# A change to a kernel

A Trainium2 kernel in raw Bass. Each change is traced through the code before it is run; then its result is given, and at the end why.

## The inputs

The reference program's inputs, by name, type and shape:

~~~text
x: float32 [12500, 128]
src: int32 [400000]
dst: int32 [400000]
edge_attr_64: float32 [400000, 64]
L0_gnn_W: float32 [128, 128]
L0_gnn_a_left: float32 [16, 8]
L0_gnn_a_right: float32 [16, 8]
L0_gnn_bias: float32 [128]
L1_gnn_Wq: float32 [128, 128]
L1_gnn_bq: float32 [128]
L1_gnn_Wk: float32 [128, 128]
L1_gnn_bk: float32 [128]
L1_gnn_Wv: float32 [128, 128]
L1_gnn_bv: float32 [128]
L1_gnn_We: float32 [64, 128]
L1_gnn_Wskip: float32 [128, 128]
L1_gnn_bskip: float32 [128]
L1_gnn_g1: float32 [128]
L1_gnn_b1: float32 [128]
L1_gnn_g2: float32 [128]
L1_gnn_b2: float32 [128]
L1_gnn_Wf1: float32 [128, 512]
L1_gnn_bf1: float32 [512]
L1_gnn_Wf2: float32 [512, 128]
L1_gnn_bf2: float32 [128]
~~~

## The kernel

This version passes the check below. Parts that the changes do not touch are left out, as marked.

~~~python
from contextlib import ExitStack
import concourse.bass as bass
from concourse import mybir
F32 = mybir.dt.float32
BF16 = mybir.dt.bfloat16
I32 = mybir.dt.int32
WORDS = 4
ALU = mybir.AluOpType
ACT = mybir.ActivationFunctionType
AX = mybir.AxisListType
P = 128
NODES, EDGES, D, H, ED, FF = 12500, 400000, 128, 8, 64, 512
# ... lines 13 to 19 left out
NPAD = BLOCKS * P
FLAG_TILES = 25
HC = C + 1
ROW0 = H * HC + H
AGG = H * HC
# ... lines 25 to 30 left out
PARTS = 3
FAR = 2.0 ** 100
NBLK = 3
EPS_LN = 1e-5
assert UNITS % RING == 0 and BLOCKS % NBLK == 0
def has(j, d, total):
    return 0 <= j + d < total if isinstance(j, int) else True
def staggered(eng, lead, lag, step, total=UNITS, ring=RING, head=0):
    head = head or ring
    for s in range(-lead, head):
        step(s, s % ring)
    with eng.Fori(head, total - 2 * ring + 1, ring) as base:
        for p in range(ring):
            step(base + p, p)
    for s in range(total - ring, total + lag):
        step(s, s % ring)
def laps(j, p, ring, n):
    if isinstance(j, int):
        return n * (j // ring + 1)
    return (j - p) * (n // ring) + n if n % ring == 0 else ((j - p) * n) // ring + n
def over_ring(eng, total, ring, step):
    for p in range(ring):
        step(p, p)
    with eng.Fori(ring, total - 2 * ring + 1, ring) as base:
        for p in range(ring):
            step(base + p, p)
    for p in range(ring):
        step(total - ring + p, p)
def gate(eng, passed):
    eng.sem_inc(passed, 1)
class Store:
    def __init__(self, nc, ctx, whole):
        self.nc, self.ctx, self.whole, self.counted = nc, ctx, whole, []
    def sb(self, name, shape, dt=F32):
        return self.ctx.enter_context(self.nc.sbuf_tensor(name, shape, dt))
    def ps(self, name, shape, dt=F32):
        return self.ctx.enter_context(self.nc.psum_tensor(name, shape, dt))
    def sem(self, name):
        self.counted.append(self.ctx.enter_context(self.nc.semaphore(name)))
        return self.counted[-1]
    def dma_sem(self, name):
        return self.whole.enter_context(self.nc.semaphore(name))
    def ring_sems(self, name, n):
        return [self.dma_sem(f"{name}{i}") for i in range(n)]
    def over(self):
        with self.nc.Block() as block:
            @block.sync
            def _(sp):
                for sem in self.counted:
                    sp.sem_clear(sem)
class Names:
    pass
def constants(nc, st, k):
# ... lines 84 to 90 left out
    with nc.Block() as block:
        @block.gpsimd
        def _(pool):
            nc.gpsimd.iota(iota_i[:, :], pattern=[[1, P]], base=0, channel_multiplier=0).then_inc(iota_s, 1)
            nc.gpsimd.iota(part_i[:, :], pattern=[[0, 1]], base=0, channel_multiplier=1).then_inc(iota_s, 1)
            nc.gpsimd.iota(unit_i[:, :], pattern=[[1, UNITS]], base=0, channel_multiplier=0).then_inc(iota_s, 1)
        @block.vector
        def _(dve):
# ... lines 99 to 111 left out
        def _(sp):
            n = 0
            for dst, src in k.loads:
                sp.dma_start(dst, src).then_inc(k.loaded, 16)
                n += 16
            sp.wait_ge(k.loaded, n)
def unit_tables(nc, st, k, a):
# ... lines 119 to 131 left out
    step = st.sem("u_step")
# ... lines 133 to 135 left out
    with nc.Block() as block:
        @block.sync
        def _(sp):
            sp.dma_start(last_i[:, :], a["last_dst"].to_broadcast([BLOCKS, GROUPS])).then_inc(last_in, 16)
        @block.vector
        def _(dve):
# ... lines 142 to 174 left out
        def _(pe):
            pe.wait_ge(begun_s, 1)
            for i in range(2):
                nc.tensor.matmul(pb[i][:, :], k.ones[0:BLOCKS, :], begun[:, i * half:(i + 1) * half],
                                 start=True, stop=True).then_inc(counted, 1)
            pe.wait_ge(met_s, 1)
            for i in range(2):
                nc.tensor.matmul(pm[i][:, :], k.ones[0:BLOCKS, :], met[:, i * (GPAD // 2):(i + 1) * (GPAD // 2)],
                                 start=True, stop=True).then_inc(counted, 1)
class RunFlags:
# ... lines 185 to 201 left out
    def on_vector(self, dve):
        nc = self.nc
        dve.wait_ge(self.come, 32)
        nc.vector.tensor_tensor(self.flag[:, :], self.here[:, :], self.prev[:, :], ALU.not_equal).then_inc(self.made, 1)
        dve.wait_ge(self.made, 1)
        nc.vector.tensor_scalar(self.neg[:, :], self.flag[:, :], -3.0e38, None, ALU.mult).then_inc(self.made, 1)
class NodeCodes:
# ... lines 209 to 217 left out
    def on_vector(self, dve):
# ... lines 219 to 235 left out
    def on_scalar(self, act):
        act.wait_ge(self.made, 12)
        act.dma_start(self.to.rearrange("b r c -> b (r c)"), self.rows[:, :, :, :].rearrange("b r a c -> b (r a c)")).then_inc(self.out, 16)
class EdgeCodes:
# ... lines 240 to 256 left out
    def on_vector(self, dve):
# ... lines 258 to 274 left out
    def on_scalar(self, act):
# ... lines 276 to 288 left out
    def stored(self, act):
        act.wait_ge(self.out, 16 * EDGE_ROWS)
class Split:
    def __init__(self, nc, st, name, shape):
        self.nc = nc
        self.left = [st.sb(f"{name}_left{i}", shape) for i in range(2)]
        self.part_done = [st.sem(f"{name}_part{i}") for i in range(2)]
        self.left_done = [st.sem(f"{name}_leftd{i}") for i in range(2)]
    def on_vector(self, dve, j, value, part, done):
        nc = self.nc
        for i in range(PARTS):
            last = nc.vector.tensor_copy(part(i), value)
            if i == PARTS - 1:
                last.then_inc(done, 1)
                return
            last.then_inc(self.part_done[i], 1)
            dve.wait_ge(self.part_done[i], j + 1)
            left = self.left[i]
            nc.vector.tensor_tensor(left[tuple(slice(None) for _ in left.shape)], value, part(i), ALU.subtract).then_inc(self.left_done[i], 1)
            dve.wait_ge(self.left_done[i], j + 1)
            value = left[tuple(slice(None) for _ in left.shape)]
def project0(nc, st, k, a, table0, tgt0, neg_rows, node_codes):
# ... lines 311 to 316 left out
    split = Split(nc, st, "p_split", [P, 3, H])
    pw = st.ps("p_pw", [P, 2 * H])
    pp = [st.ps(f"p_pp{i}", [P, 3, D + 2 * H]) for i in range(NBLK)]
    w_ready, w_mm = st.sem("p_w_ready"), st.sem("p_w_mm")
    x_in = st.ring_sems("p_x_in", NBLK)
    mm_done, res_done, copied = st.sem("p_mm_done"), st.sem("p_res_done"), st.sem("p_copied")
    ones_set = st.sem("p_ones_set")
    stored = st.ring_sems("p_stored", NBLK)
    steps = BLOCKS // 3
# ... lines 326 to 328 left out
    with nc.Block() as block:
        @block.sync
        def _(sp):
            def step(j, p):
                if has(j, -NBLK, steps):
                    sp.wait_ge(mm_done, j - NBLK + 1)
                sp.dma_start(xt[:, p, :], xs[bass.ds(j, 1), :, :].rearrange("o p c -> (o p) c")).then_inc(x_in[p], 16)
            over_ring(sp, steps, NBLK, step)
        @block.gpsimd
        def _(pool):
            flags.on_pool(pool)
        @block.tensor
        def _(pe):
            nc.tensor.matmul(pw[:, :], k.w0t[:, :], k.att0[:, :], start=True, stop=True).then_inc(w_mm, 1)
            pe.wait_ge(w_ready, 2)
            def step(j, p):
                if has(j, -NBLK, steps):
                    pe.wait_ge(res_done, j - NBLK + 1)
                pe.wait_ge(x_in[p], laps(j, p, NBLK, 16))
                for b in range(3):
                    last = nc.tensor.matmul(pp[p][:, b, :], xt[:, p, b * P:(b + 1) * P], wcat[:, :], start=True, stop=True)
                last.then_inc(mm_done, 1)
            over_ring(pe, steps, NBLK, step)
        @block.vector
        def _(dve):
            nc.vector.tensor_copy(wcat[:, 0:D], k.w0[:, :]).then_inc(w_ready, 1)
            dve.wait_ge(w_mm, 1)
# ... lines 356 to 361 left out
            def step(j, p):
                if has(j, -NBLK, steps):
                    dve.wait_ge(stored[p], laps(j - NBLK, p, NBLK, 32))
                dve.wait_ge(mm_done, j + 1)
                for b in range(3):
                    nc.vector.tensor_copy(res[:, p, b, 0:AGG].rearrange("p (h c) -> p h c", c=HC)[:, :, 0:C],
                                          pp[p][:, b, 0:D].rearrange("p (h c) -> p h c", c=C)).then_inc(copied, 1)
                nc.vector.tensor_copy(res[:, p, :, AGG:], pp[p][:, :, D:D + H]).then_inc(copied, 1)
                split.on_vector(dve, j, pp[p][:, :, D + H:], lambda i: parts[:, p, :, i, :], res_done)
            over_ring(dve, steps, NBLK, step)
        @block.scalar
        def _(act):
            nodes.on_scalar(act)
            def step(j, p):
                act.wait_ge(res_done, j + 1)
                act.wait_ge(copied, 4 * j + 4)
                act.dma_start(t0[bass.ds(j, 1), :, :, :].rearrange("o p b c -> (o p) b c"), res[:, p, :, :]).then_inc(stored[p], 16)
                act.dma_start(t1[bass.ds(j, 1), :, :, :].rearrange("o p b c -> (o p) b c"), parts[:, p, :, :, :].rearrange("p b i h -> p b (i h)")).then_inc(stored[p], 16)
            over_ring(act, steps, NBLK, step)
            for p in range(NBLK):
                act.wait_ge(stored[p], laps(steps - NBLK + p, p, NBLK, 32))
            act.wait_ge(nodes.out, 16)
def rows_of(table, b):
    return table.rearrange("(b p) c -> b p c", p=P)[bass.ds(b, 1), :, :].rearrange("o p c -> (o p) c")
def layer_buffers(nc, st, u, name, sum_banks):
# ... lines 387 to 395 left out
    u.p_sum = [st.ps(f"{name}_p_sum{i}", [P, H, HC]) for i in range(sum_banks)]
    u.cols_in = st.ring_sems(name + "_cols_in", RING)
    u.stored = st.ring_sems(name + "_stored", RING)
# ... lines 399 to 401 left out
    u.acc_done, u.sp_passed = st.sem(name + "_acc_done"), st.sem(name + "_sp_passed")
def unit_registers(nc, sp, k, regs, j):
    sp.load(regs, k.ureg[0:1, bass.ds(j, 1), :].rearrange("a o c -> a (o c)"))
    return (sp.snap(regs[0], min_val=0, max_val=GROUPS - 1), sp.snap(regs[1], min_val=0, max_val=BLOCKS - 1),
            sp.snap(regs[2], min_val=0, max_val=BLOCKS - 1))
def store_sums(nc, sp, u, j, p, blk, agg):
    sp.wait_ge(u.acc_done, j + 1)
    gate(sp, u.sp_passed)
    if has(j, -1, UNITS):
        q = (p - 1) % RING
        sp.wait_ge(u.stored[q], laps(j - 1, q, RING, 16))
        gate(sp, u.sp_passed)
    sp.dma_start(rows_of(agg, blk), u.acc[:, p, :, :].rearrange("p h c -> p (h c)")).then_inc(u.stored[p], 16)
def store_last_sums(nc, sp, k, u, agg):
# ... lines 416 to 418 left out
    for p in range(RING):
        sp.wait_ge(u.stored[p], laps(UNITS - RING + p, p, RING, 16))
def load_targets(nc, sp, a, u, j, p, grp):
    if has(j, -RING, UNITS):
        sp.wait_ge(u.rel_done, j - RING + 1)
        gate(sp, u.sp_passed)
    sp.dma_start(u.cols[:, p, :], a["dst_cols"][bass.ds(grp, 1), :, :].rearrange("o p c -> (o p) c")).then_inc(u.cols_in[p], 16)
class Gather:
    def __init__(self, nc, st, k, a, name, table, width):
# ... lines 428 to 432 left out
        self.gathered = st.ring_sems(name + "_gathered", RING)
        self.indexed, self.landed, self.passed = (st.sem(name + n) for n in ("_indexed", "_landed", "_pool_passed"))
        self.loaded, self.free = (nc.gpsimd.alloc_register(name + n) for n in ("_loaded", "_free"))
# ... lines 436 to 441 left out
    def on_pool(self, pool, units_read):
# ... lines 443 to 445 left out
        def step(g, p):
            slot, half, before = p % RING, p // RING, (p - 1) % RING
            if slot == 0:
                pool.wait_ge(self.indexed, laps(g, 0, RING, RING) // RING if isinstance(g, int) else g // RING + 1)
                gate(pool, self.passed)
            if has(g, -RING, GPAD):
                pool.wait_ge(units_read, pool.snap(self.free, min_val=1, max_val=UNITS))
                gate(pool, self.passed)
            for t in range(TILES):
# ... lines 455 to 458 left out
                if t == 0 and has(g, 1 - RING, GPAD):
                    pool.load(self.loaded, self.k.free_at[0:1, bass.ds(g + 1, 1)])
                    pool.reg_alu(self.free, self.loaded, 1, ALU.max)
            if has(g, -1, GPAD):
                pool.wait_ge(self.gathered[before], laps(g - 1, before, RING, 16 * TILES))
                gate(pool, self.landed)
            if slot == 0 and has(g, RING, GPAD):
                self.copy_index(g + RING, 1 - half)
        over_ring(pool, GPAD, PACK, step)
# ... lines 468 to 475 left out
    def wait_landed(self, dve):
        dve.wait_ge(self.landed, dve.snap(self.need, min_val=1, max_val=GROUPS))
        gate(dve, self.passed)
def unit_scalars(nc, act, k, u, j, p, last_use):
    if has(j, -RING, UNITS):
        act.wait_ge(last_use, j - RING + 1)
    nc.scalar.copy(u.unit[:, p, :], k.ucol[:, bass.ds(j, 1), :].rearrange("p o c -> p (o c)")).then_inc(u.ucol_in, 1)
def place_edges(nc, dve, u, j, p):
    dve.wait_ge(u.cols_in[p], laps(j, p, RING, 16))
    dve.wait_ge(u.ucol_in, j + 1)
    nc.vector.tensor_scalar(u.rel[:, p, :], u.cols[:, p, :], u.unit[:, p, 0:1], None, ALU.subtract).then_inc(u.rel_done, 1)
# ... lines 487 to 492 left out
        last = nc.vector.tensor_scalar(u.hot[:, p, t, :], k.iota_b[:, :], u.rel[:, p, t:t + 1], None, ALU.is_equal)
    last.then_inc(u.hot_done, 1)
def copy_hot(nc, act, u, j, p):
# ... lines 496 to 498 left out
    nc.scalar.copy(u.hot_f[:, p, :, :], u.hot[:, p, :, :]).then_inc(u.hot_f_done, 1)
# ... lines 500 to 504 left out
        last = nc.tensor.transpose(u.p_hot[:, t, :], u.hot[:, p, t, :], k.ident_b[:, :])
    last.then_inc(u.hot_mm, 1)
def copy_hot_t(nc, act, u, j, p, last_use):
# ... lines 508 to 510 left out
    nc.scalar.copy(u.hot_t[:, p, :, :], u.p_hot[:, :, :]).then_inc(u.hot_t_done, 1)
# ... lines 512 to 518 left out
        last = nc.tensor.matmul(u.p_sum[p % banks][:, :, :].rearrange("p h c -> p (h c)"), u.hot_f[:, p, t, :],
                                u.wgt[:, p, t, :, :].rearrange("p h c -> p (h c)"), start=(t == 0), stop=(t == TILES - 1))
    last.then_inc(u.sum_mm, 1)
def gat_layer(nc, st, k, a, table0, tgt0, agg0, edge_codes):
    u = Names()
    layer_buffers(nc, st, u, "g", 2)
    tblk = st.sb("g_tblk", [P, RING, PARTS, H], BF16)
    score = st.sb("g_score", [P, RING, TILES * H])
    leak = st.sb("g_leak", [P, RING, TILES, H])
    p_tgt = [st.ps(f"g_p_tgt{i}", [P, TILES, H]) for i in range(2)]
    p_w = [st.ps(f"g_p_w{i}", [P, TILES, H]) for i in range(2)]
    tblk_in = st.ring_sems("g_tblk_in", RING)
# ... lines 531 to 536 left out
    with nc.Block() as block:
        @block.sync
        def _(sp):
            def step(j, p):
                grp, blk, old = unit_registers(nc, sp, k, regs, j)
                load_targets(nc, sp, a, u, j, p, grp)
                if has(j, -RING, UNITS):
                    sp.wait_ge(tgt_mm, j - RING + 1)
                    gate(sp, u.sp_passed)
                sp.dma_start(tblk[:, p, :, :].rearrange("p i h -> p (i h)"), rows_of(tgt0, blk)).then_inc(tblk_in[p], 16)
                if has(j, -RING, UNITS):
                    store_sums(nc, sp, u, j - RING, p, old, agg0)
            gather.load(sp)
            over_ring(sp, UNITS, RING, step)
            store_last_sums(nc, sp, k, u, agg0)
        @block.gpsimd
        def _(pool):
            gather.on_pool(pool, u.wgt_done)
        @block.vector
        def _(dve):
            codes.on_vector(dve)
            nc.vector.memset(u.acc[:, RING - 1, :, :], 0.0).then_inc(zeroed, 1)
            dve.wait_ge(zeroed, 1)
            def step(s, p):
                if has(s, 3, UNITS):
                    place_edges(nc, dve, u, s + 3, (p + 3) % RING)
                if has(s, 1, UNITS):
# ... lines 564 to 568 left out
                    nc.vector.tensor_tensor(score[:, q, :].rearrange("p (t h) -> p t h", h=H), here, p_tgt[q % 2][:, :, :], ALU.add).then_inc(score_done, 1)
                if has(s, -1, UNITS):
                    j, q = s - 1, (p - 1) % RING
                    dve.wait_ge(u.sum_mm, j + 1)
                    if has(j, -RING, UNITS):
                        dve.wait_ge(u.stored[q], laps(j - RING, q, RING, 16))
                    if has(j, -1, UNITS):
                        dve.wait_ge(u.acc_done, j)
                    nc.vector.scalar_tensor_tensor(
                        out=u.acc[:, q, :, :].rearrange("p h c -> p (h c)"), in0=u.acc[:, (q - 1) % RING, :, :].rearrange("p h c -> p (h c)"),
                        scalar=u.unit[:, q, 1:2], in1=u.p_sum[q % 2][:, :, :].rearrange("p h c -> p (h c)"),
                        op0=ALU.mult, op1=ALU.add).then_inc(u.acc_done, 1)
                if has(s, 3, UNITS):
                    make_hot(nc, dve, k, u, s + 3, (p + 3) % RING)
                if has(s, 1, UNITS):
                    j, q = s + 1, (p + 1) % RING
                    dve.wait_ge(score_done, j + 1)
                    nc.vector.scalar_tensor_tensor(
                        out=leak[:, q, :, :].rearrange("p t h -> p (t h)"), in0=score[:, q, :], scalar=0.2,
                        in1=score[:, q, :], op0=ALU.mult, op1=ALU.max).then_inc(leak_done, 1)
                if has(s, 0, UNITS):
# ... lines 590 to 593 left out
                    nc.vector.tensor_tensor(
                        u.wgt[:, p, :, :, :], rows[:, bass.ds(slot, 1), :, 0:AGG].rearrange("p o t (h c) -> p (o t) h c", h=H),
                        p_w[p % 2][:, :, :].unsqueeze(3).to_broadcast([P, TILES, H, HC]), ALU.mult).then_inc(u.wgt_done, 1)
                if has(s, 1, UNITS):
                    dve.reg_mov(last_slot, gather.at)
            staggered(dve, 3, 1, step)
        @block.scalar
        def _(act):
            codes.load(act)
            codes.on_scalar(act)
            def step(s, p):
                if has(s, 4, UNITS):
                    unit_scalars(nc, act, k, u, s + 4, (p + 4) % RING, u.acc_done)
                if has(s, 3, UNITS):
                    copy_hot(nc, act, u, s + 3, (p + 3) % RING)
                    copy_hot_t(nc, act, u, s + 3, (p + 3) % RING, tgt_mm)
                if has(s, 1, UNITS):
                    j, q = s + 1, (p + 1) % RING
                    act.wait_ge(leak_done, j + 1)
                    if has(j, -2, UNITS):
                        act.wait_ge(u.wgt_done, j - 1)
                    nc.scalar.activation(p_w[q % 2][:, :, :], leak[:, q, :, :], ACT.Exp).then_inc(u.exp_done, 1)
            staggered(act, 4, 0, step)
            codes.stored(act)
        @block.tensor
        def _(pe):
            def step(s, p):
                if has(s, 2, UNITS):
                    j, q = s + 2, (p + 2) % RING
                    pe.wait_ge(u.hot_t_done, j + 1)
                    pe.wait_ge(tblk_in[q], laps(j, q, RING, 16))
                    if has(j, -2, UNITS):
                        pe.wait_ge(score_done, j - 1)
                    for t in range(TILES):
                        for i in range(PARTS):
                            last = nc.tensor.matmul(p_tgt[q % 2][:, t, :], u.hot_t[:, q, t, :], tblk[:, q, i, :],
                                                    start=(i == 0), stop=(i == PARTS - 1))
                    last.then_inc(tgt_mm, 1)
                if has(s, 3, UNITS):
                    transpose_hot(nc, pe, k, u, s + 3, (p + 3) % RING)
                if has(s, 0, UNITS):
                    sum_edges(nc, pe, u, s, p)
            staggered(pe, 3, 0, step)
def step_rows(table, j):
    return table.rearrange("(s b p) c -> s p b c", b=NBLK, p=P)[bass.ds(j, 1), :, :, :].rearrange("o p b c -> (o p) b c")
class LayerNorm:
    def __init__(self, nc, st, name):
        self.nc = nc
        self.stats = st.sb(name + "_stats", [P, NBLK, 6])
        self.mv = st.sb(name + "_mv", [P, NBLK, 2])
        self.std = st.sb(name + "_std", [P, NBLK])
        self.rstd = st.sb(name + "_rstd", [P, NBLK])
        self.stats_done, self.mv_done = st.sem(name + "_stats_done"), st.sem(name + "_mv_done")
        self.passed = st.sem(name + "_passed")
        self.std_done, self.rstd_done = st.sem(name + "_std_done"), st.sem(name + "_rstd_done")
    def moments(self, dve, j, y):
        nc = self.nc
        for b in range(NBLK):
            last = nc.vector.bn_stats(self.stats[:, b, :], y[:, b, :])
        last.then_inc(self.stats_done, 1)
        dve.wait_ge(self.stats_done, j + 1)
        gate(dve, self.passed)
        for b in range(NBLK):
            last = nc.vector.bn_aggr(self.mv[:, b, :], self.stats[:, b, :])
        last.then_inc(self.mv_done, 1)
    def normalize(self, dve, j, y, out, done):
        nc = self.nc
        dve.wait_ge(self.std_done, j + 1)
        nc.vector.reciprocal(self.rstd[:, :], self.std[:, :]).then_inc(self.rstd_done, 1)
        dve.wait_ge(self.rstd_done, j + 1)
        for b in range(NBLK):
            last = nc.vector.tensor_scalar(out[:, b, :], y[:, b, :], self.mv[:, b, 0:1], self.rstd[:, b:b + 1],
                                           ALU.subtract, ALU.mult)
        last.then_inc(done, 1)
    def on_scalar(self, act, k, j):
        act.wait_ge(self.mv_done, j + 1)
        self.nc.scalar.activation(self.std[:, :], self.mv[:, :, 1], ACT.Sqrt, bias=k.eps[:, 0:1]).then_inc(self.std_done, 1)
# ... lines 671 to 781 stand in the diff
    u.acc = st.sb("e_acc", [P, RING, H, HC])
    hot_f = st.sb("e_hot_f", [P, RING, TILES, P])
    hot_t = st.sb("e_hot_t", [P, RING, TILES, P], BF16)
    last_hot = st.sb("e_last_hot", [P, RING, TILES, P], BF16)
    wgt = st.sb("e_wgt", [P, RING, TILES, H, HC])
    ke = st.sb("e_ke", [P, 2, TILES, D])
    ve = st.sb("e_ve", [P, 4, TILES, H, HC])
    attr = st.sb("e_attr", [2 * ED, RING, TILES // 2, P])
    code = st.sb("e_code", [P, RING, TILES * P], BF16)
    node_code = st.sb("e_node_code", [P, RING, 2, P], BF16)
    neg = st.sb("e_neg", [TILES * H, RING, P])
    qblk = st.sb("e_qblk", [P, RING, PARTS, D], BF16)
    prod = st.sb("e_prod", [P, TILES * H, C])
    logit = st.sb("e_logit", [P, RING, TILES, H])
    runmax = st.sb("e_runmax", [TILES * H, 2, P])
    high = st.sb("e_high", [P, 2, TILES, H], BF16)
    low = st.sb("e_low", [P, 2, TILES, H], BF16)
    far = st.sb("e_far", [P, H], BF16)
    one_row = st.sb("e_one_row", [P, P], BF16)
    less_far = st.sb("e_less_far", [P, TILES * H], BF16)
    newmax = st.sb("e_newmax", [P, 2, H])
    top = st.sb("e_top", [P, 2, H])
    top_high = st.sb("e_top_high", [P, 2, H], BF16)
    top_low = st.sb("e_top_low", [P, 2, H], BF16)
    drop = st.sb("e_drop", [P, 2, H])
    scale = st.sb("e_scale", [P, 2, H])
    shifted = st.sb("e_shifted", [P, 2, TILES, H])
    scaled = st.sb("e_scaled", [P, H, HC])
    p_x = st.ps("e_p_x", [P, TILES, P])
    p_y = st.ps("e_p_y", [P, TILES, P])
    p_e_wide = st.ps("e_p_e", [P, TILES, 2 * D])
    p_e = p_e_wide[:, :, 0:D]
    p_q = st.ps("e_p_q", [P, TILES, D])
    p_both = st.ps("e_p_sum", [P, 512])
    p_sum = p_both[:, 0:AGG]
    p_w = p_both[:, AGG:AGG + TILES * H].rearrange("p (t h) -> p t h", t=TILES)
    p_turn = st.ps("e_p_turn", [P, 512])
    p_lt = p_turn[0:TILES * H, 0:P]
    p_top = p_turn[:, P:P + TILES * H].rearrange("p (t h) -> p t h", t=TILES)
    p_max = st.ps("e_p_max", [P, 512])
    p_run_flat = p_max[:, 0:TILES * H]
    p_run = p_run_flat.rearrange("p (t h) -> p t h", t=TILES)
    p_node = p_max[:, TILES * H:2 * TILES * H].rearrange("p (t h) -> p t h", t=TILES)
    u.stored = st.ring_sems("e_stored", RING)
    e_in = st.ring_sems("e_e_in", RING)
    code_in = st.ring_sems("e_code_in", RING)
    blk_in = st.ring_sems("e_blk_in", RING)
    u.ucol_in, u.acc_done, u.sp_passed = (st.sem("e_" + n) for n in ("ucol_in", "acc_done", "sp_passed"))
    hot_t_mm, hot_t_done, last_hot_mm, last_hot_done, hot_mm, hot_f_done = (
        st.sem("e_" + n) for n in ("hot_t_mm", "hot_t_done", "last_hot_mm", "last_hot_done", "hot_mm", "hot_f_done"))
# ... lines 832 to 839 left out
    gather = Gather(nc, st, k, a, "e", kv_table, 2 * D)
    GROUP_TILES = edge_codes.rearrange("(g t) r e -> g r t e", t=TILES)
    GROUP_NEG = neg_rows.rearrange("(g t) h e -> g (t h) e", t=TILES)
    with nc.Block() as block:
        @block.sync
        def _(sp):
# ... lines 846 to 849 left out
            def step(j, p):
                grp = sp.snap(regs[3 * p], min_val=0, max_val=GROUPS - 1)
                blk = sp.snap(regs[3 * p + 1], min_val=0, max_val=BLOCKS - 1)
                if has(j, -RING, UNITS):
                    sp.wait_ge(hot_mm, j - RING + 1)
                    gate(sp, u.sp_passed)
                    sp.wait_ge(last_hot_mm, j - RING + 1)
                    gate(sp, u.sp_passed)
                    sp.wait_ge(hot_t_mm, j - RING + 1)
                    gate(sp, u.sp_passed)
# ... lines 860 to 863 left out
                if has(j, -RING, UNITS):
                    sp.wait_ge(e_mm, j - RING + 1)
                    gate(sp, u.sp_passed)
                sp.dma_start(attr[:, p, :, :].rearrange("p b e -> p (b e)"), a["attr_t"][bass.ds(grp, 1), :, :].rearrange("o p c -> (o p) c")).then_inc(e_in[p], 16)
                if has(j, -RING, UNITS):
                    sp.wait_ge(q_mm, j - RING + 1)
                    gate(sp, u.sp_passed)
                sp.dma_start(qblk[:, p, :, :].rearrange("p i c -> p (i c)"), rows_of(q_table, blk)).then_inc(blk_in[p], 16)
                if has(j, -RING, UNITS):
                    sp.wait_ge(run_done, j - RING + 1)
                    gate(sp, u.sp_passed)
# ... lines 875 to 889 left out
        @block.gpsimd
        def _(pool):
            gather.on_pool(pool, ve_done)
        @block.vector
        def _(dve):
# ... lines 895 to 907 left out
            gate(dve, code_ready)
            def step(s, p):
# ... lines 910 to 914 left out
                if has(s, -1, UNITS):
# ... lines 916 to 918 left out
                    nc.vector.tensor_tensor(scaled[:, :, :], u.acc[:, (p - 2) % RING, :, :],
                                            scale[:, c, :].unsqueeze(2).to_broadcast([P, H, HC]), ALU.mult).then_inc(scaled_done, 1)
                if has(s, 0, UNITS):
                    dve.wait_ge(u.ucol_in, s + 1)
                    dve.wait_ge(newmax_done, s + 1)
                    nc.vector.scalar_tensor_tensor(out=top[:, b, :], in0=top[:, c, :], scalar=u.unit[:, p, 2:3], in1=newmax[:, b, :],
                                                   op0=ALU.add, op1=ALU.max).then_inc(top_done, 1)
                if has(s, 1, UNITS):
                    dve.wait_ge(blk_in[n], laps(s + 1, n, RING, 32))
                    dve.wait_ge(lt_mm, s + 2)
                    nc.vector.tensor_tensor_scan(runmax[:, c, :], neg[:, n, :], p_lt, -3.0e38, ALU.add, ALU.max).then_inc(run_done, 1)
                if has(s, 0, UNITS):
                    dve.wait_ge(top_done, s + 1)
                    nc.vector.tensor_tensor(drop[:, b, :], top[:, c, :], top[:, b, :], ALU.subtract).then_inc(drop_done, 1)
                if has(s, 3, UNITS):
# ... lines 934 to 936 left out
                    nc.vector.tensor_tensor(ke[:, c, :, :], here[:, :, 0:D], p_e[:, :, :], ALU.add).then_inc(ke_done, 1)
                if has(s, 0, UNITS):
                    dve.wait_ge(top_high_done, s + 1)
                    nc.vector.tensor_tensor(top_low[:, b, :], top[:, b, :], top_high[:, b, :], ALU.subtract).then_inc(top_low_done, 1)
                if has(s, 3, UNITS):
                    if has(s, -1, UNITS):
                        dve.wait_ge(wgt_done, s)
                    nc.vector.tensor_tensor(ve[:, (p + 3) % 4, :, :, 0:C], here[:, :, D:].rearrange("p t (h c) -> p t h c", h=H),
                                            p_e[:, :, :].rearrange("p t (h c) -> p t h c", h=H), ALU.add).then_inc(ve_done, 1)
                if has(s, 2, UNITS):
                    dve.wait_ge(ke_done, s + 3)
                    dve.wait_ge(q_mm, s + 3)
                    nc.vector.tensor_tensor(prod[:, :, :].rearrange("p (t h) c -> p t (h c)", t=TILES), ke[:, b, :, :], p_q[:, :, :], ALU.mult).then_inc(prod_done, 1)
                if has(s, 4, UNITS):
                    gather.advance(dve, s + 4, n4)
                if has(s, 0, UNITS):
                    dve.wait_ge(top_mm, s + 1)
                    nc.vector.tensor_tensor(shifted[:, b, :, :], logit[:, p, :, :], p_top, ALU.subtract).then_inc(shifted_done, 1)
                if has(s, 1, UNITS):
                    dve.wait_ge(high_done, s + 2)
                    nc.vector.tensor_tensor(low[:, c, :, :], p_run, high[:, c, :, :], ALU.subtract).then_inc(low_done, 1)
                if has(s, 2, UNITS):
                    dve.wait_ge(prod_done, s + 3)
                    nc.vector.tensor_reduce(out=logit[:, n2, :, :].rearrange("p t h -> p (t h)"), in_=prod[:, :, :], op=ALU.add, axis=AX.X).then_inc(logit_done, 1)
                if has(s, 0, UNITS):
                    dve.wait_ge(exp_done, s + 1)
                    nc.vector.tensor_tensor(
                        wgt[:, p, :, :, :], ve[:, p % 4, :, :, :], p_w.unsqueeze(3).to_broadcast([P, TILES, H, HC]), ALU.mult).then_inc(wgt_done, 1)
            staggered(dve, 4, 1, step)
        @block.scalar
        def _(act):
            one = k.ones[:, 0:1]
            def step(s, p):
                b = p % 2
                c, n3, n4 = 1 - b, (p + 3) % RING, (p + 4) % RING
                if has(s, 0, UNITS):
# ... lines 973 to 975 left out
                    nc.scalar.copy(top_high[:, b, :], top[:, b, :]).then_inc(top_high_done, 1)
# ... lines 977 to 979 left out
                    nc.scalar.activation(scale[:, b, :], drop[:, b, :], ACT.Exp, bias=u.unit[:, p, 2:3]).then_inc(scale_done, 1)
                if has(s, -1, UNITS):
                    q = (p - 1) % RING
                    if has(s, -1 - RING, UNITS):
                        act.wait_ge(u.stored[q], laps(s - 1 - RING, q, RING, 16))
                    act.wait_ge(sum_mm, s)
                    nc.scalar.copy(u.acc[:, q, :, :].rearrange("p h c -> p (h c)"), p_sum).then_inc(u.acc_done, 1)
                if has(s, 1, UNITS):
# ... lines 988 to 991 left out
                    nc.scalar.copy(high[:, c, :, :], p_run).then_inc(high_done, 1)
                if has(s, 0, UNITS):
# ... lines 994 to 997 left out
                    nc.scalar.activation(p_w, shifted[:, b, :, :], ACT.Exp).then_inc(exp_done, 1)
                if has(s, 4, UNITS):
# ... lines 1000 to 1003 left out
                    nc.scalar.activation(hot_t[:, n4, :, :], p_x[:, :, :], ACT.Relu, bias=one).then_inc(hot_t_done, 1)
                if has(s, 3, UNITS):
# ... lines 1006 to 1008 left out
                    nc.scalar.activation(hot_f[:, n3, :, :], p_y[:, :, :], ACT.Relu, bias=one).then_inc(hot_f_done, 1)
# ... lines 1010 to 1012 left out
                    nc.scalar.activation(last_hot[:, n3, :, :], p_x[:, :, :], ACT.Relu, bias=one).then_inc(last_hot_done, 1)
            staggered(act, 4, 1, step)
        @block.tensor
        def _(pe):
            pe.wait_ge(zeroed, 6)
            pe.wait_ge(code_ready, 3)
            def step(s, p):
                b = p % 2
                c, n, n2, n3, n4 = 1 - b, (p + 1) % RING, (p + 2) % RING, (p + 3) % RING, (p + 4) % RING
                if has(s, -1, UNITS):
# ... lines 1023 to 1028 left out
                    nc.tensor.matmul(p_sum, k.ident[:, :], scaled[:, :, :].rearrange("p h c -> p (h c)"), start=False, stop=True).then_inc(sum_mm, 1)
                if has(s, 1, UNITS):
# ... lines 1031 to 1034 left out
                    gate(pe, pe_passed)
                    nc.tensor.transpose(p_run_flat, runmax[:, c, :], k.ident[0:TILES * H, 0:TILES * H]).then_inc(run_mm, 1)
# ... lines 1037 to 1044 left out
                if has(s, 4, UNITS):
# ... lines 1046 to 1049 left out
                    pe.wait_ge(code_in[n4], laps(s + 4, n4, RING, 32))
                    nc.tensor.matmul(p_x[:, :, :].rearrange("p t e -> p (t e)"), node_code[:, n4, 0, :], code[:, n4, :], start=True, stop=True).then_inc(hot_t_mm, 1)
                    pe.wait_ge(e_in[n4], laps(s + 4, n4, RING, 16))
# ... lines 1053 to 1071 left out
                if has(s, 3, UNITS):
                    pe.wait_ge(code_in[n3], laps(s + 3, n3, RING, 32))
# ... lines 1074 to 1085 left out
                if has(s, 2, UNITS):
# ... lines 1087 to 1091 left out
                    nc.tensor.transpose(p_lt, logit[:, n2, :, :].rearrange("p t h -> p (t h)"), k.ident[:, :]).then_inc(lt_mm, 1)
                if has(s, 3, UNITS):
                    pe.wait_ge(blk_in[n3], laps(s + 3, n3, RING, 32))
# ... lines 1095 to 1101 left out
def finish(nc, st, k, agg1, node1, out):
# ... lines 1103 to 1115 left out
    xb = st.sb("z_xb", [P, NBLK, D])
# ... lines 1117 to 1120 left out
    stats = [st.sb(f"z_stats{i}", [P, NBLK, 6]) for i in range(3)]
    mv = st.sb("z_mv", [P, 3 * NBLK, 2])
    std = st.sb("z_std", [P, 3 * NBLK])
    rstd = st.sb("z_rstd", [P, 3 * NBLK])
    p_t = st.ps("z_p_t", [P, NBLK * P])
# ... lines 1126 to 1128 left out
    loaded_a = st.ring_sems("z_loaded_a", NBLK)
    loaded_x = st.ring_sems("z_loaded_x", NBLK)
    stored = st.ring_sems("z_stored", NBLK)
    den_done, rec_done, conv_done, y1_done, t1_done, hb_done = (st.sem("z_" + n) for n in ("den_done", "rec_done", "conv_done", "y1_done", "t1_done", "hb_done"))
    t_mm, ht_done, f_mm, act_done, o_mm = (st.sem("z_" + n) for n in ("t_mm", "ht_done", "f_mm", "act_done", "o_mm"))
    y2_done, t2_done, xb_done, y3_done, res_done = (st.sem("z_" + n) for n in ("y2_done", "t2_done", "xb_done", "y3_done", "res_done"))
    stats1_done, stats2_done, stats3_done, mv_done, std_done, rstd_done = (
        st.sem("z_" + n) for n in ("stats1_done", "stats2_done", "stats3_done", "mv_done", "std_done", "rstd_done"))
    passed, ready = st.sem("z_passed"), st.sem("z_ready")
    steps = BLOCKS // NBLK
# ... lines 1139 to 1145 left out
    with nc.Block() as block:
        @block.sync
        def _(sp):
            def step(j, p):
                if has(j, -NBLK, steps):
                    sp.wait_ge(y1_done, j - NBLK + 1)
                sp.dma_start(agg[:, p, :, :, :].rearrange("p b h c -> p b (h c)"), step_rows(agg1, j)).then_inc(loaded_a[p], 16)
                sp.dma_start(skip[:, p, :, :], half_rows(0, j)).then_inc(loaded_a[p], 16)
                if has(j, -NBLK, steps):
                    sp.wait_ge(xb_done, j - NBLK + 1)
                    gate(sp, passed)
                sp.dma_start(x1[:, p, :, :], half_rows(1, j)).then_inc(loaded_x[p], 16)
            sp.dma_start(less_bf2[:, :], k.bf2_col).then_inc(row_in, 16)
            over_ring(sp, steps, NBLK, step)
        @block.vector
        def _(dve):
# ... lines 1162 to 1166 left out
            def moments(y, i, count, stats_done):
                for b in range(NBLK):
                    last = nc.vector.bn_stats(stats[i][:, b, :], y[:, b, :])
                last.then_inc(stats_done, 1)
                dve.wait_ge(stats_done, count)
                gate(dve, passed)
                for b in range(NBLK):
                    last = nc.vector.bn_aggr(mv[:, i * NBLK + b, :], stats[i][:, b, :])
                return last
# ... lines 1176 to 1243 left out
        def _(pe):
# ... lines 1245 to 1267 left out
        def _(act):
# ... lines 1269 to 1288 left out
        def _(pool):
            def step(j, p):
                pool.wait_ge(res_done, j + 1)
                pool.dma_start(step_rows(out, j), res[:, p, :, :]).then_inc(stored[p], 16)
            over_ring(pool, steps, NBLK, step)
            for p in range(NBLK):
                pool.wait_ge(stored[p], laps(steps - NBLK + p, p, NBLK, 16))
def build(nc, a, out):
    def scratch(name, shape):
        return nc.dram_tensor(name, shape, F32, kind="Internal").ap()
    table0 = scratch("table0", [NPAD, ROW0])
    tgt0 = nc.dram_tensor("tgt0", [NPAD, PARTS * H], BF16, kind="Internal").ap()
    q_table = nc.dram_tensor("q_table", [NPAD, PARTS * D], BF16, kind="Internal").ap()
    agg0 = scratch("agg0", [NPAD, AGG])
    kv_table = scratch("kv_table", [NPAD, 2 * D])
    node1 = scratch("node1", [NPAD, NODE1])
# ... lines 1305 to 1309 left out
        st = Store(nc, ctx, ctx)
        k = Names()
        k.iota, k.ident, k.ones = st.sb("k_iota", [P, P]), st.sb("k_ident", [P, P]), st.sb("k_ones", [P, P])
        k.iota_b, k.ident_b = st.sb("k_iota_b", [P, P], BF16), st.sb("k_ident_b", [P, P], BF16)
        k.eps, k.part, k.block_start = st.sb("k_eps", [P, 1]), st.sb("k_part", [P, 1]), st.sb("k_block_start", [P, 1])
# ... lines 1315 to 1319 left out
        k.bias0 = st.sb("k_bias0", [P, D])
        k.wcat1, k.bcat1, k.we = st.sb("k_wcat1", [P, 4 * D]), st.sb("k_bcat1", [P, 4 * D]), st.sb("k_we", [2 * ED, 2 * D])
# ... lines 1322 to 1325 left out
        k.loaded = st.dma_sem("k_loaded")
# ... lines 1327 to 1397 left out
~~~

## The check

Each version is built for the chip and then run in the instruction-level simulator with its race detector on. The run must end, and the outputs must be finite and agree with the reference within bounds. A version can fail by a data race, a semaphore race, a deadlock, NaN or inf, wrong values, a read of memory that it has not written, or a refusal by the build. The simulator fills memory that was never written with NaN and refuses most reads of bytes that still belong to an earlier tile.

## Change 1, to the kernel above

~~~diff
--- before.py
+++ after.py
@@ -671,111 +671,187 @@
 def middle(nc, st, k, a, agg0, kv_table, q_table, node1):
     agg = st.sb("m_agg", [P, NBLK, NBLK, H, HC])
     xin = st.sb("m_xin", [P, NBLK, NBLK, D])
+    xb = st.sb("m_xb", [P, NBLK, NBLK, D])
     den = st.sb("m_den", [P, NBLK, H])
     rec = st.sb("m_rec", [P, NBLK, H])
     att = st.sb("m_att", [P, NBLK, D])
-    attb = st.sb("m_attb", [P, NBLK, D])
-    y = st.sb("m_y", [P, NBLK, D])
+    y = st.sb("m_y", [P, NBLK, NBLK, D])
+    stats = st.sb("m_stats", [P, NBLK, 6])
+    mv = st.sb("m_mv", [P, NBLK, NBLK, 2])
+    std = st.sb("m_std", [P, NBLK])
+    rstd = st.sb("m_rstd", [P, NBLK, NBLK])
+    shift = st.sb("m_shift", [P, NBLK, NBLK])
     x1t = st.sb("m_x1t", [P, NBLK, P])
+    x1b = st.sb("m_x1b", [P, NBLK, NBLK, D])
     node = st.sb("m_node", [P, NBLK, NBLK, NODE1])
     kv = st.sb("m_kv", [P, NBLK, NBLK, 2 * D])
+    q = st.sb("m_q", [P, NBLK, D])
+    left = [st.sb(f"m_left{i}", [P, NBLK, D]) for i in range(2)]
+    qparts = st.sb("m_qparts", [P, NBLK, NBLK, PARTS, D], BF16)
     p_t = st.ps("m_p_t", [P, NBLK, P])
-    p_w = [st.ps(f"m_p_w{b}", [P, 4 * D]) for b in range(NBLK)]
-    qparts = st.sb("m_qparts", [P, NBLK, NBLK, PARTS, D], BF16)
-    q = st.sb("m_q", [P, NBLK, D])
-    split = Split(nc, st, "m_split", [P, NBLK, D])
-    q_done = st.sem("m_q_done")
-    ln = LayerNorm(nc, st, "m_ln")
+    p_w = st.ps("m_p_w", [P, NBLK, 4 * D])
     loaded = st.ring_sems("m_loaded", NBLK)
-    stored = st.ring_sems("m_stored", NBLK)
-    scaled, den_done, rec_done = st.sem("m_scaled"), st.sem("m_den_done"), st.sem("m_rec_done")
-    att_done, attb_done, y_done = st.sem("m_att_done"), st.sem("m_attb_done"), st.sem("m_y_done")
-    x1_done, t_mm, x1t_done = st.sem("m_x1_done"), st.sem("m_t_mm"), st.sem("m_x1t_done")
-    w_mm, split_done, node_done = st.sem("m_w_mm"), st.sem("m_split_done"), st.sem("m_node_done")
+    stored_n = st.ring_sems("m_stored_n", NBLK)
+    stored_q = st.ring_sems("m_stored_q", NBLK)
+    scaled, passed, sp_passed = st.sem("m_scaled"), st.sem("m_passed"), st.sem("m_sp_passed")
+    xb_done, den_done, rec_done, att_done, y_done = (st.sem("m_" + n) for n in ("xb_done", "den_done", "rec_done", "att_done", "y_done"))
+    stats_done, mv_done, std_done, rstd_done, shift_done = (
+        st.sem("m_" + n) for n in ("stats_done", "mv_done", "std_done", "rstd_done", "shift_done"))
+    x1_done, x1b_done, t_mm, x1t_done, w_mm = (st.sem("m_" + n) for n in ("x1_done", "x1b_done", "t_mm", "x1t_done", "w_mm"))
+    kv_done, node_done, q_done, left_done, part_done = (st.sem("m_" + n) for n in ("kv_done", "node_done", "q_done", "left_done", "part_done"))
     steps = BLOCKS // NBLK
+    def over_blocks(row):
+        return row.unsqueeze(1).to_broadcast([P, NBLK, D])
     with nc.Block() as block:
         @block.sync
         def _(sp):
             def step(j, p):
                 if has(j, -NBLK, steps):
                     sp.wait_ge(y_done, j - NBLK + 1)
+                    gate(sp, sp_passed)
                 sp.dma_start(agg[:, p, :, :, :].rearrange("p b h c -> p b (h c)"), step_rows(agg0, j)).then_inc(loaded[p], 16)
                 sp.dma_start(xin[:, p, :, :], step_rows(a["x_rows"], j)).then_inc(loaded[p], 16)
+                if has(j, -2, steps):
+                    o = (p - 2) % NBLK
+                    sp.wait_ge(part_done, PARTS * (j - 1))
+                    gate(sp, sp_passed)
+                    sp.dma_start(step_rows(q_table, j - 2), qparts[:, o, :, :, :].rearrange("p b i c -> p b (i c)")).then_inc(stored_q[o], 16)
             over_ring(sp, steps, NBLK, step)
+            for j in range(steps - 2, steps):
+                sp.wait_ge(part_done, PARTS * (j + 1))
+                gate(sp, sp_passed)
+                sp.dma_start(step_rows(q_table, j), qparts[:, j % NBLK, :, :, :].rearrange("p b i c -> p b (i c)")).then_inc(stored_q[j % NBLK], 16)
+            for p in range(NBLK):
+                sp.wait_ge(stored_q[p], laps(steps - NBLK + p, p, NBLK, 16))
+        @block.gpsimd
+        def _(pool):
+            def step(s, p):
+                if has(s, 2, steps):
+                    n = (p + 2) % NBLK
+                    pool.wait_ge(loaded[n], laps(s + 2, n, NBLK, 32))
+                    if has(s, -1, steps):
+                        pool.wait_ge(y_done, s)
+                    nc.gpsimd.tensor_tensor(xb[:, n, :, :], xin[:, n, :, :], over_blocks(k.bias0[:, :]), ALU.add).then_inc(xb_done, 1)
+                if has(s, 0, steps):
+                    o = p
+                    pool.wait_ge(x1_done, s + 1)
+                    if has(s, -NBLK, steps):
+                        pool.wait_ge(node_done, s - NBLK + 1)
+                    nc.gpsimd.tensor_tensor(x1b[:, p, :, :], node[:, o, :, D:], over_blocks(k.bcat1[:, 3 * D:]), ALU.add).then_inc(x1b_done, 1)
+                if has(s, -1, steps):
+                    o = (p - 1) % NBLK
+                    pool.wait_ge(kv_done, s)
+                    gate(pool, passed)
+                    pool.dma_start(step_rows(kv_table, s - 1), kv[:, o, :, :]).then_inc(stored_n[o], 16)
+                    pool.wait_ge(node_done, s)
+                    gate(pool, passed)
+                    pool.dma_start(step_rows(node1, s - 1), node[:, o, :, :]).then_inc(stored_n[o], 16)
+            staggered(pool, 2, 1, step, steps, NBLK)
+            for p in range(NBLK):
+                pool.wait_ge(stored_n[p], laps(steps - NBLK + p, p, NBLK, 32))
         @block.vector
         def _(dve):
             nc.vector.tensor_scalar(k.wcat1[:, 0:D], k.wcat1[:, 0:D], float(C) ** -0.5, None, ALU.mult).then_inc(scaled, 1)
             nc.vector.tensor_scalar(k.bcat1[:, 0:D], k.bcat1[:, 0:D], float(C) ** -0.5, None, ALU.mult).then_inc(scaled, 1)
             dve.wait_ge(scaled, 2)
             def step(s, p):
-                j, n = s + 1, (p + 1) % NBLK
+                j, n, o = s + 1, (p + 1) % NBLK, p
                 if has(s, 1, steps):
                     dve.wait_ge(loaded[n], laps(j, n, NBLK, 32))
                     nc.vector.tensor_scalar(den[:, :, :], agg[:, n, :, :, C], 1e-16, None, ALU.add).then_inc(den_done, 1)
+                if has(s, 0, steps):
+                    dve.wait_ge(w_mm, s + 1)
+                    nc.vector.tensor_tensor(q[:, :, :], p_w[:, :, 0:D], over_blocks(k.bcat1[:, 0:D]), ALU.add).then_inc(q_done, 1)
+                if has(s, 1, steps):
                     dve.wait_ge(den_done, j + 1)
                     nc.vector.reciprocal(rec[:, :, :], den[:, :, :]).then_inc(rec_done, 1)
+                if has(s, 0, steps):
+                    if has(s, -NBLK, steps):
+                        dve.wait_ge(stored_n[o], laps(s - NBLK, o, NBLK, 32))
+                    nc.vector.tensor_tensor(kv[:, o, :, :], p_w[:, :, D:3 * D],
+                                            k.bcat1[:, D:3 * D].unsqueeze(1).to_broadcast([P, NBLK, 2 * D]), ALU.add).then_inc(kv_done, 1)
+                if has(s, 1, steps):
                     dve.wait_ge(rec_done, j + 1)
                     nc.vector.tensor_tensor(att[:, :, :].rearrange("p b (h c) -> p b h c", h=H), agg[:, n, :, :, 0:C],
                                             rec[:, :, :].unsqueeze(3).to_broadcast([P, NBLK, H, C]), ALU.mult).then_inc(att_done, 1)
+                if has(s, 0, steps):
+                    dve.wait_ge(part_done, PARTS * s + 1)
+                    nc.vector.tensor_tensor(left[0][:, :, :], q[:, :, :], qparts[:, o, :, 0, :], ALU.subtract).then_inc(left_done, 1)
+                if has(s, 1, steps):
                     dve.wait_ge(att_done, j + 1)
-                    nc.vector.tensor_tensor(attb[:, :, :], att[:, :, :], k.bias0[:, :].unsqueeze(1).to_broadcast([P, NBLK, D]), ALU.add).then_inc(attb_done, 1)
-                    dve.wait_ge(attb_done, j + 1)
-                    nc.vector.tensor_tensor(y[:, :, :], attb[:, :, :], xin[:, n, :, :], ALU.add).then_inc(y_done, 1)
+                    dve.wait_ge(xb_done, j + 1)
+                    if has(s, -2, steps):
+                        dve.wait_ge(x1_done, s - 1)
+                    nc.vector.tensor_tensor(y[:, n, :, :], att[:, :, :], xb[:, n, :, :], ALU.add).then_inc(y_done, 1)
+                if has(s, 0, steps):
+                    dve.wait_ge(x1b_done, s + 1)
+                    nc.vector.tensor_tensor(node[:, o, :, 0:D], p_w[:, :, 3 * D:], x1b[:, o, :, :], ALU.add).then_inc(node_done, 1)
+                if has(s, 1, steps):
                     dve.wait_ge(y_done, j + 1)
-                    ln.moments(dve, j, y[:, :, :])
+                    for b in range(NBLK):
+                        last = nc.vector.bn_stats(stats[:, b, :], y[:, n, b, :])
+                    last.then_inc(stats_done, 1)
                 if has(s, 0, steps):
-                    dve.wait_ge(w_mm, s + 1)
+                    dve.wait_ge(part_done, PARTS * s + 2)
+                    nc.vector.tensor_tensor(left[1][:, :, :], left[0][:, :, :], qparts[:, o, :, 1, :], ALU.subtract).then_inc(left_done, 1)
+                if has(s, 1, steps):
+                    dve.wait_ge(stats_done, j + 1)
+                    gate(dve, passed)
                     for b in range(NBLK):
-                        w = p_w[b]
-                        nc.vector.tensor_tensor(kv[:, p, b, :], w[:, D:3 * D], k.bcat1[:, D:3 * D], ALU.add).then_inc(split_done, 1)
-                        nc.vector.tensor_tensor(q[:, b, :], w[:, 0:D], k.bcat1[:, 0:D], ALU.add).then_inc(split_done, 1)
-                        nc.vector.tensor_tensor(node[:, p, b, 0:D], w[:, 3 * D:], k.bcat1[:, 3 * D:], ALU.add).then_inc(split_done, 1)
+                        last = nc.vector.bn_aggr(mv[:, n, b, :], stats[:, b, :])
+                    last.then_inc(mv_done, 1)
+                    dve.wait_ge(std_done, j + 1)
+                    nc.vector.reciprocal(rstd[:, n, :], std[:, :]).then_inc(rstd_done, 1)
+                    dve.wait_ge(rstd_done, j + 1)
+                    nc.vector.scalar_tensor_tensor(out=shift[:, n, :], in0=mv[:, n, :, 0], scalar=-1.0, in1=rstd[:, n, :],
+                                                   op0=ALU.mult, op1=ALU.mult).then_inc(shift_done, 1)
+            staggered(dve, 1, 0, step, steps, NBLK)
+        @block.scalar
+        def _(act):
+            def step(s, p):
+                j, n, o = s + 1, (p + 1) % NBLK, p
+                if has(s, 0, steps):
+                    if has(s, -NBLK, steps):
+                        act.wait_ge(stored_q[o], laps(s - NBLK, o, NBLK, 16))
+                    act.wait_ge(q_done, s + 1)
+                    nc.scalar.copy(qparts[:, o, :, 0, :], q[:, :, :]).then_inc(part_done, 1)
+                    for i in range(2):
+                        act.wait_ge(left_done, 2 * s + i + 1)
+                        nc.scalar.copy(qparts[:, o, :, i + 1, :], left[i][:, :, :]).then_inc(part_done, 1)
                 if has(s, 1, steps):
+                    act.wait_ge(mv_done, j + 1)
+                    nc.scalar.activation(std[:, :], mv[:, n, :, 1], ACT.Sqrt, bias=k.eps[:, 0:1]).then_inc(std_done, 1)
                     if has(j, -NBLK, steps):
-                        dve.wait_ge(stored[n], laps(j - NBLK, n, NBLK, 48))
-                    ln.normalize(dve, j, y[:, :, :], node[:, n, :, D:], x1_done)
-                if has(s, 0, steps):
-                    dve.wait_ge(split_done, 9 * s + 9)
-                    nc.vector.tensor_tensor(node[:, p, :, 0:D], node[:, p, :, 0:D], node[:, p, :, D:], ALU.add).then_inc(node_done, 1)
-                    split.on_vector(dve, s, q[:, :, :], lambda i: qparts[:, p, :, i, :], q_done)
-            staggered(dve, 1, 0, step, steps, NBLK)
+                        act.wait_ge(stored_n[n], laps(j - NBLK, n, NBLK, 32))
+                    act.wait_ge(shift_done, j + 1)
+                    for b in range(NBLK):
+                        last = nc.scalar.activation(node[:, n, b, D:], y[:, n, b, :], ACT.Identity, bias=shift[:, n, b:b + 1], scale=rstd[:, n, b:b + 1])
+                    last.then_inc(x1_done, 1)
+                    if has(s, 0, steps):
+                        act.wait_ge(w_mm, s + 1)
+                    act.wait_ge(t_mm, j + 1)
+                    nc.scalar.copy(x1t[:, :, :], p_t[:, :, :]).then_inc(x1t_done, 1)
+            staggered(act, 1, 0, step, steps, NBLK)
         @block.tensor
         def _(pe):
             pe.wait_ge(scaled, 2)
             def step(j, p):
+                o = p
                 pe.wait_ge(x1_done, j + 1)
                 if has(j, -1, steps):
                     pe.wait_ge(x1t_done, j)
                 for b in range(NBLK):
-                    last = nc.tensor.transpose(p_t[:, b, :], node[:, p, b, D:], k.ident[:, :])
+                    last = nc.tensor.transpose(p_t[:, b, :], node[:, o, b, D:], k.ident[:, :])
                 last.then_inc(t_mm, 1)
+                if has(j, -1, steps):
+                    pe.wait_ge(q_done, j)
+                    pe.wait_ge(kv_done, j)
+                    pe.wait_ge(node_done, j)
                 pe.wait_ge(x1t_done, j + 1)
-                if has(j, -1, steps):
-                    pe.wait_ge(node_done, j)
                 for b in range(NBLK):
-                    last = nc.tensor.matmul(p_w[b][:, :], x1t[:, b, :], k.wcat1[:, :], start=True, stop=True)
+                    last = nc.tensor.matmul(p_w[:, b, :], x1t[:, b, :], k.wcat1[:, :], start=True, stop=True)
                 last.then_inc(w_mm, 1)
             over_ring(pe, steps, NBLK, step)
-        @block.scalar
-        def _(act):
-            def step(j, p):
-                ln.on_scalar(act, k, j)
-                act.wait_ge(t_mm, j + 1)
-                if has(j, -1, steps):
-                    act.wait_ge(w_mm, j)
-                nc.scalar.copy(x1t[:, :, :], p_t[:, :, :]).then_inc(x1t_done, 1)
-            over_ring(act, steps, NBLK, step)
-        @block.gpsimd
-        def _(pool):
-            def step(j, p):
-                pool.wait_ge(node_done, j + 1)
-                pool.dma_start(step_rows(kv_table, j), kv[:, p, :, :]).then_inc(stored[p], 16)
-                pool.dma_start(step_rows(node1, j), node[:, p, :, :]).then_inc(stored[p], 16)
-                pool.wait_ge(q_done, j + 1)
-                pool.dma_start(step_rows(q_table, j), qparts[:, p, :, :, :].rearrange("p b i c -> p b (i c)")).then_inc(stored[p], 16)
-            over_ring(pool, steps, NBLK, step)
-            for p in range(NBLK):
-                pool.wait_ge(stored[p], laps(steps - NBLK + p, p, NBLK, 48))
 def edge_layer(nc, st, k, a, kv_table, q_table, neg_rows, edge_codes, node_codes, agg1):
     u = Names()
     u.unit = st.sb("e_unit", [P, RING, 3])
~~~

### Trace

1. Hunk list; only `middle` is altered.
 - Buffers: `xb`, `x1b` and ringed `y`, `mv`, `rstd`, `shift` are new; `attb`, `LayerNorm` and `Split` go; `left[0..1]`, `stats`, `std` are single.
 - PSUM: three `p_w[b]` become one `p_w` `[P, NBLK, 4*D]`; `p_t` stays.
 - Semaphores: `stored` splits into `stored_n` (32 a lap) and `stored_q` (16 a lap); `part_done` counts 3 a step, `left_done` 2.
 - SP: stores `q_table` two steps late.
 - Pool: adds `xb`, `x1b`; stores kv and node one step late.
 - DVE: interleaves block s (after matmul) with block s+1 (before it).
 - ACT: makes the bf16 parts, the square root, the normalization and `x1t`.
 - PE: waits on `q_done`, `kv_done`, `node_done`.

2. Space and PSUM. One `p_w` row is 4*128*4 = 2048 bytes, so `p_w[:, b, :]` is one bank when the tensor starts on a bank; `p_t` is 1536 bytes. That needs 4 banks, as before. Does `p_w` start on a bank? The allocator's line is not printed. The old `p_w[0]` also followed `p_t` and took a 2 KiB matmul, which the Trainium skill allows only inside one bank, so an unpadded start would already have broken it. The large SBUF buffers (`agg` 4896, four of 4608, `node` and `kv` 9216 each, `qparts` 6912) leave the layer well under 70 KiB.

3. Loop bounds. `staggered(dve, 1, 0, step, steps, NBLK)` runs s = -1..2 by hand, then bases 3, 6, up to `steps - 6`, then `steps-3..steps-1`. Pool's lead 2, lag 1 adds s = -2 and s = `steps`. In the dynamic loop s runs from 3 to `steps-4`, so s+2 < steps and s-3 >= 0, and treating every `has` as true is right. Slots: s = -1 has p = 2, n = 0, which matches j = 0. At p = 2, n = 0, `laps(j, n, NBLK, 32)` sees j-n = base+3: 32*(base+3)/3+32, right. `laps(s - NBLK, o, NBLK, 32)` at base 3 gives 32, one lap.

4. Input ring. SP reloads `agg`/`xin` slot p at j after `y_done >= j-2`, meaning y of j-3 has finished. Could Pool still be reading `xin`? Y waits `xb_done, j + 1`, so Pool's read is over. DVE's readers of `agg`, `den` and `att`, finish before y through `rec_done` and `att_done`. `xb` slot: Pool at s writes block s+2 after `y_done >= s`, so y of s-1, the slot's last reader, is over.

5. `y`, `rstd`, `shift`, `mv`. ACT now reads `y[:, n, b, :]` late. Y of j is written after `dve.wait_ge(x1_done, s - 1)`: with j = 3, s = 2, it asks for 1, which is x1 of block 0. Correct. The same wait covers `rstd` and `shift`, read by those activations, and `mv`. `std`: ACT rewrites it after `mv_done` of j+1, which DVE raises after waiting on `rstd_done` of j. `stats`: rewritten after `std_done`, itself behind `mv_done`.
 DVE read-after-write chains: the Trainium skill says the drain does not protect these. `bn_aggr` waits `stats_done`; `shift` waits `rstd_done`, and mv is behind `std_done`; `bn_stats` waits `y_done`. All closed.

6. The split. ACT copies part 0 after `q_done >= s+1`; DVE makes `left[0]` after `part_done >= 3s+1`; ACT part 1 after `left_done >= 2s+1`; DVE `left[1]` after `3s+2`; part 2 after `2s+2`. For s = 0: 1, 1, 1, 2, 2. Does `left[1]` read `left[0]` unsynchronized? `part_done` 3s+2 came after ACT had waited on the `left_done` of `left[0]`. Closed. Overwriting `left[0]` at s+1 needs `part_done` 3s+4, raised after ACT read it and after `left_done` 2s+2. `left[1]` follows likewise. `q` at s+1: DVE already waited 3s+2, behind both reads of q. Only ACT increments `part_done` and only DVE `left_done`, so no other increment can meet a wait. `qparts` slot reuse waits `stored_q` 16 a lap.
 SP stores block j-2 at `part_done >= 3*(j-1)`: j = 2 asks 3. The tail asks 3*(j+1) for the last two blocks. Right slots: o = (p-2)%3.

7. `node` and `kv`. ACT writes `node[:, n, b, D:]` after `stored_n[n]` lap of j-3. PE's transpose of j-3 was seen through `t_mm`; Pool's `x1b` read of j-3 precedes the node store. DVE's `kv` waits `stored_n[o]` for s-3, which also covers `node[..., 0:D]` later in the same step. Both stores add 16 each to one semaphore and only full 32 laps are waited; the next lap's stores follow the DVE wait. `x1b` slot: Pool waits `node_done >= s-2`, so node of s-3 has read it. DVE waits `x1b_done >= s+1`. Pool's node store waits `node_done >= s`; ACT's half it had already waited through `x1_done`.

8. PE and `x1t`. PE transposes j after `x1t_done >= j`, so ACT no longer reads `p_t`. It writes `p_w` after `q_done`, `kv_done` and `node_done >= j`, the three DVE readers. ACT rewrites `x1t` after `w_mm >= s+1`, the matmuls of s. PE may write `p_t` while DVE reads `p_w`; the banks differ under step 2.

9. Deadlock? Step s in the middle: Pool's `xb` of s+2 needs SP's load s+2, issued after SP's q store of s-1, needing `part_done` 3s, from ACT step s-1. The load needs `y_done >= s`, DVE step s-2. Pool `x1b` of s needs x1 of s, ACT step s-1. DVE `node` of s needs that. ACT's x1 of s+1 needs the node store of s-2, issued in Pool step s-1 after DVE step s-2; that Pool step needs load s+1, behind parts of s-2. ACT and DVE inside step s alternate: q, part 0, left 0, part 1, left 1, part 2; left 1 does not wait on part 2, and `mv_done` comes after left 1 on DVE while ACT needs only left 1 for part 2. ACT's `shift_done` follows `std_done`. Every dependency goes to an earlier place. First trip: DVE s = -1 needs `xb` of 0, made in Pool s = -2, from SP step 0. No cycle. At s = `steps-1`, no s+1 work is asked; Pool at `steps` stores the last block.

10. Operands and arithmetic. `ACT.Identity` with `scale=rstd`, `bias=shift`, where shift = -mean*rstd, gives (y-mean)*rstd. The Trainium skill says ACTIVATE takes [128,1] pointer operands for both. Pool touches no PSUM (`xin`, `node`, `k.bias0`, `k.bcat1`, `xb`, `x1b` and `kv` are in SBUF), so its ban on PSUM holds. DVE instructions have at most one PSUM input each. `k.bcat1[:, 3*D:]` is outside the scaled 0:D, so Pool need not wait on `scaled`. Additions are regrouped only: att + (x + bias), w + (x1 + b). ACT rounds to bf16 in SBUF, and the remainders subtract what was stored.

11. Weighing. No step found a fault. The riskiest new access is ACT's late read of `y`, closed by `dve.wait_ge(x1_done, s - 1)`; next is the `node` slot shared by four engines and a DMA, closed by the `stored_n` waits. What remains open is unseen builder behaviour on multi-bank `p_w` and the semaphore totals. The forecast is a pass.

Verdict before the run: it passes the check (chance of passing: 84 in 100).

### Result

The version passed the check. It also gave the right result on a Trainium2 chip.

## Why change 1 passed

A near version deadlocked:

~~~text
DeadlockException: Deadlock detected!
simulate(): machine quiescent with 11 timeline(s) still parked — deadlock:
  Core 0: ACT waits for SP, SP waits for ACT.
  The program has branches, so an instruction said to be still to come may never run.
  Core 0: ACT is stuck at I-6264 (EventSemaphore, just before kernel.py:817): m_stored_q0 (Sem199) is 128 and must be >= 144. SP I-4975 (DMACopy, kernel.py:718) adds 16 on each pass of its loop, and SP is stuck in that loop at I-4970; 1 more instruction would add to it.
[cut]
~~~

From that version to this one (the hunks that bear on the fault; 5 others are left out):

~~~diff
--- before.py
+++ after.py
@@ -747,5 +747,5 @@
                     gate(pool, passed)
                     pool.dma_start(step_rows(node1, s - 1), node[:, o, :, :]).then_inc(stored_n[o], 16)
-            staggered(pool, 2, 1, step, steps, 2 * NBLK)
+            staggered(pool, 2, 1, step, steps, NBLK)
             for p in range(NBLK):
                 pool.wait_ge(stored_n[p], laps(steps - NBLK + p, p, NBLK, 32))
@@ -799,16 +799,16 @@
                     gate(dve, passed)
                     for b in range(NBLK):
-                        last = nc.vector.bn_aggr(mv[:, f, b, :], stats[:, b, :])
+                        last = nc.vector.bn_aggr(mv[:, n, b, :], stats[:, b, :])
                     last.then_inc(mv_done, 1)
                     dve.wait_ge(std_done, j + 1)
-                    nc.vector.reciprocal(rstd[:, f, :], std[:, :]).then_inc(rstd_done, 1)
+                    nc.vector.reciprocal(rstd[:, n, :], std[:, :]).then_inc(rstd_done, 1)
                     dve.wait_ge(rstd_done, j + 1)
-                    nc.vector.scalar_tensor_tensor(out=shift[:, f, :], in0=mv[:, f, :, 0], scalar=-1.0, in1=rstd[:, f, :],
+                    nc.vector.scalar_tensor_tensor(out=shift[:, n, :], in0=mv[:, n, :, 0], scalar=-1.0, in1=rstd[:, n, :],
                                                    op0=ALU.mult, op1=ALU.mult).then_inc(shift_done, 1)
-            staggered(dve, 1, 0, step, steps, 2 * NBLK)
+            staggered(dve, 1, 0, step, steps, NBLK)
         @block.scalar
         def _(act):
             def step(s, p):
-                j, n, o, f = s + 1, (p + 1) % NBLK, p % NBLK, (p + 1) % 2
+                j, n, o = s + 1, (p + 1) % NBLK, p
                 if has(s, 0, steps):
                     if has(s, -NBLK, steps):
@@ -832,10 +832,10 @@
                     act.wait_ge(t_mm, j + 1)
                     nc.scalar.copy(x1t[:, :, :], p_t[:, :, :]).then_inc(x1t_done, 1)
-            staggered(act, 1, 0, step, steps, 2 * NBLK)
+            staggered(act, 1, 0, step, steps, NBLK)
         @block.tensor
         def _(pe):
             pe.wait_ge(scaled, 2)
             def step(j, p):
-                o = p % NBLK
+                o = p
                 pe.wait_ge(x1_done, j + 1)
                 if has(j, -1, steps):
~~~

The easiest place to break is loop coverage: `staggered(act, 1, 0, step, steps, NBLK)` and its Pool and DVE twins. The rule is in the code: `staggered` runs a head, then `eng.Fori(head, total - 2 * ring + 1, ring)`, then `range(total - ring, total + lag)`. With the default `head`, which is `ring`, these meet only when `total` is a multiple of `ring`.

The near version passed `2 * NBLK`. The line that sets `BLOCKS` is left out, but the message fits `steps` = 33. With ring 6 the loop takes bases 6, 12, 18 and ends at s = 23, while the tail starts at 27, so 24, 25 and 26 never run on those engines. ACT at s = 27 waits for `laps(24, 0, 3, 16)` = 144. `m_stored_q0` stands at 128, as printed, which is eight laps: blocks 0, 3 and so on to 21.

SP adds the ninth lap at j = 26, after `part_done` reaches 3 * 25 = 75. ACT skipped three steps, so it stands at 72. That is likely SP's wait at I-4970, which the message does not name.

With ring 3 the loop takes bases 3 to 27, ending at s = 29, and the tail starts at 30. Three slots per buffer, such as `mv[:, n, b, :]`, let a period of three serve.

The trace in hindsight. The forecast was right. Step 3 decided it: "bases 3, 6, up to `steps - 6`", which is 27 at 33 steps, followed by the tail from 30. Step 3 took for granted that `steps` is a multiple of 3; the printed assert only makes `BLOCKS` one, and the line that sets `BLOCKS` is left out. The near message implies 33.

Step 2 rested on the unprinted allocator for the start of `p_w`; the pass and the correct chip result settle that doubt for this build. Step 9's ordering holds on recount: SP's store of block s-1 asks `part_done` 3s, which ACT step s-1 supplies.

To carry over. When a software-pipelined loop's ring argument changes, list the head, loop bases and tail with the real step count and check that no step is skipped on one engine while others run it. Check that the count is a multiple of the ring, not just that an assert on a related number holds.
